# A change to a kernel

A Trainium2 kernel in raw Bass. Each change is traced through the code before it is run; then its result is given, and at the end why.

## The inputs

The reference program's inputs, by name, type and shape:

~~~text
x: float32 [4, 256, 512]
ctx_4096: float32 [4, 64, 512]
g_xattn: float32 [2]
g_ffn: float32 [2]
L0_xattn_Wq: float32 [512, 4096]
L0_xattn_bq: float32 [4096]
L0_xattn_Wkv: float32 [512, 2048]
L0_xattn_bkv: float32 [2048]
L0_xattn_Wo: float32 [4096, 512]
L0_xattn_bo: float32 [512]
L0_ffn_w_gate_up: float32 [2752, 512]
L0_ffn_w_down: float32 [512, 1376]
L1_xattn_Wq: float32 [512, 4096]
L1_xattn_Wk: float32 [512, 1024]
L1_xattn_Wv: float32 [512, 1024]
L1_xattn_Wo: float32 [4096, 512]
L1_xattn_q_norm_w: float32 [128]
L1_xattn_k_norm_w: float32 [128]
L1_ffn_base_W: float32 [512, 512]
L1_ffn_gate_W: float32 [28, 512]
L1_ffn_lora_A: float32 [28, 8, 512]
L1_ffn_lora_B: float32 [28, 512, 8]
~~~

## The kernel

This version passes the check below. Parts that the changes do not touch are left out, as marked.

~~~python
import math
import concourse.bass as bass
from concourse import mybir
from contextlib import ExitStack
F32 = mybir.dt.float32
F32R = mybir.dt.float32r
ALU = mybir.AluOpType
ACT = mybir.ActivationFunctionType
AX = mybir.AxisListType
PART = 128
BATCH, SEQ, HID = 4, 256, 512
CTX = 64
CH = HID // PART
NT = BATCH * SEQ // PART
HD = 128
NKV = 8
GH = 4
# ... lines 18 to 25 left out
KVW = CH * 2 * HD
QW = GH * HID
def f(ap):
    return ap.bitcast(F32)
# ... lines 30 to 44 left out
class LayerNorm:
    def __init__(self, k, sem):
        self.k = k
        self.stats, self.mv, self.ms, self.rstd, self.xn, self.turned, self.hi_done, self.split = (
            sem("ln_" + n) for n in ("stats", "mv", "ms", "rstd", "xn", "turned", "hi", "split"))
    def dve_stats(self, dve, c, t):
        k, m = self.k, NT * c + t
        dve.bn_stats(k.ln_st[:, t, :], k.x[:, t, :]).then_inc(self.stats, 1)
        dve.wait_ge(self.stats, m + 1)
        dve.bn_aggr(k.ln_mv[:, t, :], k.ln_st[:, t, :]).then_inc(self.mv, 1)
    def pool_rstd(self, pool, c, t):
        k, m = self.k, NT * c + t
        pool.wait_ge(self.mv, m + 1)
        pool.tensor_scalar(k.ln_rs[:, t:t + 1], k.ln_mv[:, t, 1:2], LN_EPS, float(HD) if c == 0 else 1.0, ALU.add, ALU.mult)
# ... lines 59 to 63 left out
    def act_norm(self, act, c, t):
        k, m = self.k, NT * c + t
        act.wait_ge(self.rstd, m + 1)
        if m >= 2:
            act.wait_ge(self.turned, m - 1)
        n = HID - 1 if c == 0 else HID
        act.activation(k.xn_tok[:, t % 2, 0:n], k.x[:, t, 0:n], ACT.Identity, bias=k.ln_nb[:, t:t + 1],
                       scale=k.ln_rs[:, t:t + 1]).then_inc(self.xn, 1)
    def pe_turn(self, pe, c, t, bank):
# ... lines 73 to 75 left out
            pe.wait_ge(self.split, m - 1)
        for i in range(CH):
            last = pe.transpose(bank[:, i * PART:(i + 1) * PART], k.xn_tok[:, t % 2, i * PART:(i + 1) * PART], k.ident[:, :])
        last.then_inc(self.turned, 1)
    def act_hi(self, act, c, t, bank):
        k, m = self.k, NT * c + t
        act.wait_ge(self.turned, m + 1)
        act.activation(k.xnT[0][:, :, t * PART:(t + 1) * PART], bank.rearrange("p (c q) -> p c q", c=CH),
                       ACT.Copy).then_inc(self.hi_done, 1)
    def dve_lo(self, dve, c, t, bank):
        k, m = self.k, NT * c + t
        dve.wait_ge(self.hi_done, m + 1)
# ... lines 88 to 94 stand in the diff
        sem("a0_" + n) for n in ("kv_in", "q_in", "o_in", "kv_hi", "q_hi", "o_hi", "kv_lo", "q_lo", "o_lo", "bias_in"))
    q_row_set, q_shifted = sem("a0_q_row_set"), sem("a0_q_shifted")
    prep_full, prep_hi, prep_free, s_full, nb_ready, p_exp, p_rec, p_ready, pt_full, pt_hi, pt_lo, o_full, x_done = (
        sem("a0_" + n) for n in ("prep_full", "prep_hi", "prep_free", "s_full", "nb", "p_exp", "p_rec",
                                 "p_ready", "pt_full", "pt_hi", "pt_lo", "o_full", "x_done"))
    OWN_PREP = {0: [("vw", 1, 0)], 1: [("vw", 2, 0)], 2: [("vw", 3, 0)], 3: [("vw", 0, 1)],
                4: [("vw", 1, 1)], 5: [("vw", 2, 1)], 6: [("vw", 3, 1)]}
    NEXT_PREP = {3: [("kv", 0)], 7: [("kv", 1)], 8: [("wk", 0), ("wk", 1), ("wk", 2)], 9: [("wk", 3), ("wk", 4), ("wk", 5)],
                 10: [("wk", 6), ("wk", 7), ("vw", 0, 0)]}
    ORDER = sum((OWN_PREP.get(s, []) + NEXT_PREP.get(s, []) for s in range(NT + 3)), [])
    LAST_ORDER = sum(OWN_PREP.values(), [])
# ... lines 106 to 112 stand in the diff
    wkv4 = [w[:, :].rearrange("p (c n) -> p c n", c=CH) for w in k.w_kv]
    ctx4 = [w[:, :].rearrange("p (c n) -> p c n", c=CH) for w in k.ctxT]
    raw_q4 = by_head(k.raw_q[:, :])
    s_bank, pt_bank, o_bank = [k.bank[3], k.bank[4]], k.bank[5], [k.bank[6], k.bank[7]]
    raw = {"kv": k.raw_kv, "q": k.raw_q, "o": k.raw_o}
    wts = {"kv": k.w_kv, "q": k.w_q, "o": k.w_o}
    width = {"kv": KVW, "q": QW, "o": QW}
    arrived, hi_of, lo_of = {"kv": kv_in, "q": q_in, "o": o_in}, {"kv": kv_hi, "q": q_hi, "o": o_hi}, {"kv": kv_lo, "q": q_lo, "o": o_lo}
    def place(base, fill, nxt=True):
        if base is None:
            at = slot = HEAD_ORDER.index(fill)
        else:
            i = (ORDER if nxt else LAST_ORDER).index(fill)
            at, slot = base + i, HEAD + i
# ... lines 127 to 136 left out
        return k.bank[t % 2]
    def spread(stat):
        return stat.unsqueeze(2).to_broadcast([PART, GH, CTX])
    def piece(kind, i):
        n = width[kind] // CONV[kind]
        return slice(i * n, (i + 1) * n)
    def bias_copy(eng):
        return eng.tensor_copy(k.bias[:, :], k.raw_kv[:, KVW:KVW + GH + 2])
    def q_last_row(eng):
        return eng.tensor_scalar(k.q_last[:, :].unsqueeze(2), raw_q4[:, :, LAST], -1.0, None, ALU.mult)
    def sync(sp):
        def weights(kind):
# ... lines 149 to 162 stand in the diff
                sp.dma_start(raw[kind][:, :], k.d["w0" + kind][bass.ts(g, PART), :]).then_inc(arrived[kind], 16)
        sp.wait_ge(kv_lo, NKV * CONV["kv"])
        k.ffn0_gate_up(sp, 0)
        sp.wait_ge(q_lo, NKV * CONV["q"])
        k.ffn0_down(sp, 0)
        sp.wait_ge(o_lo, NKV * CONV["o"])
        k.ffn0_down(sp, 1)
    def gpsimd(pool):
        def hi_piece(kind, i):
            s = piece(kind, i)
            return pool.tensor_copy(wts[kind][0][:, s], raw[kind][:, s]).then_inc(hi_of[kind], 1)
        def lo_piece(kind, g, i):
            s = piece(kind, i)
            pool.wait_ge(hi_of[kind], CONV[kind] * g + i + 1)
            pool.tensor_tensor(wts[kind][1][:, s], raw[kind][:, s], f(wts[kind][0][:, s]), ALU.subtract).then_inc(lo_of[kind], 1)
        def next_ready(g, t):
            if t == 0:
                pool.wait_ge(q_in, 16 * g + 16)
            elif 3 <= t < 6:
                pool.wait_ge(q_shifted, CONV["q"] * g + t - 2)
            elif t == 6:
                pool.wait_ge(q_shifted, CONV["q"] * g + GH)
                pool.wait_ge(o_in, 16 * g + 16)
                pool.wait_ge(prep_full, HEAD + FILLS * (g - 1) + ORDER.index(("vw", 0, 1)) + 1)
            elif t == 7:
                pool.wait_ge(prep_full, HEAD + FILLS * (g - 1) + ORDER.index(("vw", 3, 1)) + 1)
        def next_split(g, t):
            if t == 0:
                q_last_row(pool).then_inc(q_row_set, 1)
            elif 3 <= t < 7:
                hi_piece("q", t - 3)
                if t == 6:
                    hi_piece("o", 0)
                lo_piece("q", g, t - 3)
                if t == 6:
                    lo_piece("o", g, 0)
            elif t == 7:
                for h in range(1, GH):
                    hi_piece("o", h)
                for h in range(1, GH):
                    lo_piece("o", g, h)
        def split_kv(g, used):
            pool.wait_ge(kv_in, 16 * g + 16)
            pool.wait_ge(prep_free, used)
            pool.tensor_tensor(k.bias[:, :], k.raw_kv[:, KVW:KVW + GH + 2], k.zeros[:, :], ALU.add).then_inc(bias_in, 1)
            for i in range(CONV["kv"]):
                hi_piece("kv", i)
            for i in range(CONV["kv"]):
                lo_piece("kv", g, i)
        def body(g, nxt):
# ... lines 213 to 215 left out
            for t in range(NT):
# ... lines 217 to 220 left out
                pool.tensor_tensor(p, p, spread(k.rinv0[:, t % 4, :]), ALU.mult).then_inc(p_ready, 1)
                if nxt:
                    next_split(g + 1, t)
                elif t == 2:
                    k.ffn0_w_lo(pool, 0)
                elif t >= 3:
                    ln.pool_rstd(pool, 1, t - 3)
                if isinstance(g, int) and g == 0:
                    pool.tensor_tensor(k.x[:, t, :], k.x[:, t, :], k.gbo[:, :], ALU.add).then_inc(bo_added, 1)
        pool.memset(k.ident[:, :], 0.0).then_inc(ident0, 1)
        pool.memset(k.minus_half[:, :], -0.5)
        pool.memset(k.zeros[:, :], 0.0)
# ... lines 233 to 246 stand in the diff
        body(0, True)
        with pool.Fori(1, NKV - 1) as g:
# ... lines 249 to 276 stand in the diff
            if kind == "kv":
                j = fill[1]
                last = dve.scalar_tensor_tensor(
                    out=k.kvT[1][:, j, :], in0=bank[:, 0:BATCH * CTX], scalar=k.bias[:, GH + j:GH + j + 1],
                    in1=f(k.kvT[0][:, j, :]), op0=ALU.add, op1=ALU.subtract)
            elif kind == "wk":
                c, hp = divmod(fill[1], 2)
                last = dve.tensor_tensor(wk_view(k.WK[1], c, hp), wk_bank(bank), f(wk_view(k.WK[0], c, hp)), ALU.subtract)
            else:
                _, h, pr = fill
                r = slice(64 * (h % 2), 64 * (h % 2) + 64)
                for bp in range(2):
                    last = dve.tensor_tensor(k.VW[1][r, h // 2, 2 * pr + bp, :], bank[64 * bp:64 * bp + 64, :],
                                             f(k.VW[0][r, h // 2, 2 * pr + bp, :]), ALU.subtract)
            last.then_inc(prep_free, 1)
# ... lines 292 to 294 left out
        def x_add(g, t):
# ... lines 296 to 298 left out
            dve.scalar_tensor_tensor(out=k.x[:, t, :], in0=o_bank[t % 2], scalar=k.gate[:, 0:1],
                                     in1=k.x[:, t, :], op0=ALU.mult, op1=ALU.add).then_inc(x_done, 1)
        def body(g, nxt):
            base = HEAD + FILLS * g
            for s in range(NT + 3):
# ... lines 304 to 316 left out
                for fill in fills:
                    prep(base, fill, nxt)
                if 2 <= s < NT + 2:
                    t = s - 2
                    dve.wait_ge(pt_hi, n - 1)
                    dve.tensor_tensor(k.pT0[1][:, t % 2, :], pt_bank[:, 0:256], f(k.pT0[0][:, t % 2, :]),
                                      ALU.subtract).then_inc(pt_lo, 1)
                if not nxt and s == 1:
                    k.ffn0_w_hi(dve, 0)
                if not nxt and s >= 7:
                    ln.dve_lo(dve, 1, s - 7, ln_bank(s - 7))
            x_add(g, NT - 1)
        def stats(t):
            dve.wait_ge(in_x[t // 2], 16)
# ... lines 331 to 352 stand in the diff
            body(g, True)
        body(NKV - 1, False)
        ln.dve_lo(dve, 1, LN_TILES, ln_bank(LN_TILES))
    def scalar(act):
        def prep(base, fill, nxt=True):
            (at, bank), kind = place(base, fill, nxt), fill[0]
            act.wait_ge(prep_full, at + 1)
            if kind == "kv":
                j = fill[1]
                last = act.activation(k.kvT[0][:, j, :], bank[:, 0:BATCH * CTX], ACT.Identity,
                                      bias=k.bias[:, GH + j:GH + j + 1])
            elif kind == "wk":
                c, hp = divmod(fill[1], 2)
                last = act.activation(wk_view(k.WK[0], c, hp), wk_bank(bank), ACT.Copy)
            else:
                _, h, pr = fill
                r = slice(64 * (h % 2), 64 * (h % 2) + 64)
                for bp in range(2):
                    last = act.activation(k.VW[0][r, h // 2, 2 * pr + bp, :], bank[64 * bp:64 * bp + 64, :], ACT.Copy)
            last.then_inc(prep_hi, 1)
        def q_shift(g, h):
            if h == 0:
                act.wait_ge(q_row_set, g + 1)
                act.activation(raw_q4[:, :, LAST], k.bias[:, 0:GH].unsqueeze(2), ACT.Copy)
            act.activation(raw_q4[:, h, 0:HID - 1], raw_q4[:, h, 0:HID - 1], ACT.Identity,
                           bias=k.q_last[:, h:h + 1]).then_inc(q_shifted, 1)
        def body(g, nxt):
            base = HEAD + FILLS * g
            for s in range(NT + 3):
                n = NT * g + s
                for fill in steps_fills(s, nxt):
                    if fill[0] == "kv" and fill[1] == 0:
                        act.wait_ge(bias_in, g + 2)
                    prep(base, fill, nxt)
                if 2 <= s < NT + 2:
                    act.wait_ge(pt_full, n - 1)
                    act.activation(k.pT0[0][:, s % 2, :], pt_bank[:, 0:256], ACT.Copy).then_inc(pt_hi, 1)
                if s < NT:
                    act.wait_ge(nb_ready, n + 1)
                    for h in range(GH):
                        last = act.activation(k.p0[:, s % 4, h * CTX:(h + 1) * CTX],
                                              s_bank[s % 2][:, h * CTX:(h + 1) * CTX], ACT.Exp,
                                              bias=k.nb0[:, s % 2, h:h + 1], accum_out=k.sum0[:, s % 2, h:h + 1])
                    last.then_inc(p_exp, 1)
                if nxt and 3 <= s < 3 + GH:
                    q_shift(g + 1, s - 3)
                if not nxt and 5 <= s <= LN_TILES + 5:
# ... lines 400 to 420 stand in the diff
            body(g, True)
        body(NKV - 1, False)
    def tensor(pe):
        def prep(base, fill, g, nxt=True):
            (at, bank), kind = place(base, fill, nxt), fill[0]
            if not (isinstance(at, int) and at < 3):
# ... lines 427 to 442 stand in the diff
                               [w[:, 0, :] for w in k.kvT], True, True)
            else:
                _, h, pr = fill
                if (h, pr) == (0, 0):
                    pe.wait_ge(prep_free, place(base, ("kv", 1))[0] + 1)
                if pr == 0:
                    pe.wait_ge(o_lo, CONV["o"] * g + h + 1)
                last = mm3(pe, bank, [w[:, 1, pr * PART:(pr + 1) * PART] for w in k.kvT],
                           [w[:, h, :] for w in wo4], True, True)
            last.then_inc(prep_full, 1)
        def body(g, first, nxt):
            base = HEAD + FILLS * g
            for s in range(NT + 3):
                n = NT * g + s
                for fill in OWN_PREP.get(s, []):
                    prep(base, fill, g, nxt)
                for fill in NEXT_PREP.get(s, []) if nxt else []:
                    prep(base, fill, g + 1)
                if s < NT:
                    if s == 0:
                        pe.wait_ge(prep_free, base - 1)
# ... lines 464 to 466 left out
                    for c in range(CH):
                        last = mm3(pe, S, [w[:, c, s * PART:(s + 1) * PART] for w in k.xnT],
                                   [w[:, c, b, :, :] for w in k.WK], c == 0, c == CH - 1)
# ... lines 470 to 479 left out
                if s >= 3:
                    t = s - 3
                    pe.wait_ge(pt_lo, n - 2)
                    if t == 0:
                        pe.wait_ge(prep_free, place(base, ("vw", 3, 0), nxt)[0] + 1)
                    if t == 4:
                        pe.wait_ge(prep_free, place(base, ("vw", 3, 1), nxt)[0] + 1)
                    if not (first and t < 2):
                        pe.wait_ge(x_done, n - 4)
                    for hp in range(2):
                        last = mm3(pe, o_bank[t % 2], [w[:, t % 2, hp * PART:(hp + 1) * PART] for w in k.pT0],
                                   [w[:, hp, t // 2, :] for w in k.VW], hp == 0, hp == 1)
                    last.then_inc(o_full, 1)
                if not nxt and s == 6:
                    pe.wait_ge(prep_free, base + OWN)
                if not nxt and s >= 6:
                    ln.pe_turn(pe, 1, s - 6, ln_bank(s - 6))
        pe.wait_ge(ctx_lo, 1)
        prep(None, ("kv", 0), 0)
# ... lines 499 to 506 stand in the diff
        with pe.Fori(1, NKV - 1) as g:
            body(g, False, True)
        body(NKV - 1, False, False)
    run(nc, sync, gpsimd, vector, scalar, tensor)
def ffn0_buffers(k, scope, sb, pair):
    k.raw_gu1 = sb(scope, "raw_gu1", [CH * 2 * PART])
    k.w_gu = [k.w_kv, pair(scope, "w_gu1", [CH * 2 * PART])]
    k.w_dn = pair(scope, "w_dn", [IC, HID])
    k.hT = pair(scope, "hT", [IC, 512])
    k.f_tanh, k.f_a, k.f_h = (sb(scope, n, [2, 512]) for n in ("f_tanh", "f_a", "f_h"))
def ffn0_loads(k, sem):
    k.gu_in = [sem(f"f0_gu_in{n}") for n in range(2)]
    k.gu_wlo, k.dn_in, k.dn_lo = sem("f0_gu_wlo"), [sem(f"f0_dn_in{n}") for n in range(3)], sem("f0_dn_lo")
    k.DN = [(k.raw_q, 0, 4), (k.raw_o, 4, 8), (k.raw_q, 8, 11)]
    def gate_up(sp, n):
        i = n % IC
        w = CH * 2 * (ILAST if i == IC - 1 else PART)
        if n >= 2:
            sp.wait_ge(k.gu_wlo, n - 1)
        sp.dma_start((k.raw_gu1 if n % 2 else k.raw_kv)[:, 0:w], k.d["w_gu"][:, i * 1024:i * 1024 + w]).then_inc(k.gu_in[n % 2], 16)
# ... lines 527 to 529 left out
    def down(sp, j):
        raw, i0, i1 = k.DN[j]
        if j == 2:
            sp.wait_ge(k.dn_lo, 4)
        for rows, i, n in slices(i0, i1):
            src = k.d["w_down"][i * PART:i * PART + rows.stop * n, :].rearrange("(n p) c -> p n c", n=n)
            dst = raw[rows, (i - i0) * HID:(i - i0 + n) * HID].rearrange("p (n c) -> p n c", n=n)
            sp.dma_start(dst, src).then_inc(k.dn_in[j], 16)
    def chunk(n):
        w = CH * 2 * (ILAST if n % IC == IC - 1 else PART)
        hi, lo = k.w_gu[n % 2] if n else k.w_kv
        return (k.raw_gu1 if n % 2 else k.raw_kv)[:, 0:w], hi[:, 0:w], lo[:, 0:w]
    def w_hi(dve, n):
        raw, hi, _ = chunk(n)
        dve.wait_ge(k.gu_in[n % 2], 16 * (n // 2 + 1))
        dve.tensor_copy(hi, raw).then_inc(k.gu_whi, 1)
    def w_lo(eng, n):
        raw, hi, lo = chunk(n)
        eng.wait_ge(k.gu_whi, n + 1)
        eng.tensor_tensor(lo, raw, f(hi), ALU.subtract).then_inc(k.gu_wlo, 1)
    k.gu_whi = sem("f0_gu_whi")
    k.ffn0_gate_up, k.ffn0_down, k.ffn0_slices, k.ffn0_w_hi, k.ffn0_w_lo = gate_up, down, slices, w_hi, w_lo
def ffn0_phase(nc, k, sem, ln):
    gu_in, gu_wlo, dn_in, dn_lo, DN, dn_slices = k.gu_in, k.gu_wlo, k.dn_in, k.dn_lo, k.DN, k.ffn0_slices
    dn_hi = sem("f0_dn_hi")
    gu_full, tanh_done, a_done, h_done = sem("f0_gu_full"), sem("f0_tanh"), sem("f0_a"), sem("f0_h")
    h_hi, h_lo, o_full, x_done = sem("f0_h_hi"), sem("f0_h_lo"), sem("f0_o_full"), sem("f0_x_done")
    STEPS = [(half, i) for half in range(2) for i in range(IC)]
    raws = [k.raw_kv, k.raw_gu1]
# ... lines 559 to 569 left out
    with nc.Block() as block:
# ... lines 571 to 583 left out
        def _(pool):
            def dn(i):
                j, p = i // 4, slice(0, width(i))
                raw, i0, _ = DN[j]
                pool.wait_ge(dn_hi, j + 1)
                pool.tensor_tensor(k.w_dn[1][p, i, :], raw[p, (i - i0) * HID:(i - i0 + 1) * HID],
                                   f(k.w_dn[0][p, i, :]), ALU.subtract).then_inc(dn_lo, 1)
            for n, (half, i) in enumerate(STEPS):
# ... lines 592 to 599 left out
                pool.tensor_tensor(k.hT[1][p, i, :], k.f_h[p, n % 2, :], f(k.hT[0][p, i, :]), ALU.subtract).then_inc(h_lo, 1)
# ... lines 601 to 605 left out
        def _(dve):
            def dn(j):
                raw, i0, i1 = DN[j]
                dve.wait_ge(dn_in[j], 16 * len(dn_slices(i0, i1)))
                for rows, i, n in dn_slices(i0, i1):
                    last = dve.tensor_copy(k.w_dn[0][rows, i:i + n, :],
                                           raw[rows, (i - i0) * HID:(i - i0 + n) * HID].rearrange("p (n c) -> p n c", n=n))
# ... lines 613 to 615 left out
            for n, (half, i) in enumerate(STEPS):
# ... lines 617 to 623 left out
                dve.scalar_tensor_tensor(out=k.f_a[p, s, :], in0=k.f_tanh[p, s, :], scalar=1.0, in1=gate_bank[s][p, :],
                                         op0=ALU.add, op1=ALU.mult).then_inc(a_done, 1)
# ... lines 626 to 634 left out
                if i == IC - 1:
                    for j in range(4):
                        dve.wait_ge(o_full, 4 * half + j + 1)
                        t = 4 * half + j
                        dve.scalar_tensor_tensor(out=k.x[:, t, :], in0=o_bank[j][:, :], scalar=k.gate[:, 2:3],
                                                 in1=k.x[:, t, :], op0=ALU.mult, op1=ALU.add).then_inc(x_done, 1)
# ... lines 641 to 648 left out
        def _(act):
            def hi(n):
# ... lines 651 to 653 left out
                act.activation(k.hT[0][p, i, :], k.f_h[p, n % 2, :], ACT.Copy).then_inc(h_hi, 1)
            for n, (half, i) in enumerate(STEPS):
                p = slice(0, width(i))
                act.wait_ge(gu_full, n + 1)
                act.activation(k.f_tanh[p, n % 2, :], gate_bank[n % 2][p, :], ACT.Tanh, scale=0.5).then_inc(tanh_done, 1)
                hi(n)
                if ln_tiles(n - 1):
                    ln.act_norm(act, *ln_tiles(n - 1)[:2])
                if ln_tiles(n - 2):
                    ln.act_hi(act, *ln_tiles(n - 2))
            for j in range(2):
                ln.act_norm(act, 2, 4 + j)
# ... lines 666 to 668 left out
        def _(pe):
            for n, (half, i) in enumerate(STEPS):
# ... lines 671 to 674 left out
                wg = [v[:, 0:CH * 2 * w].rearrange("p (c n) -> p c n", c=CH) for v in k.w_gu[s]]
                for j, bank in enumerate((gate_bank[s], up_bank[s])):
                    for c in range(CH):
                        last = mm3(pe, bank[0:w, :], [v[:, c, j * w:(j + 1) * w] for v in wg],
                                   [v[:, c, half * 512:(half + 1) * 512] for v in k.xnT], c == 0, c == CH - 1)
# ... lines 680 to 698 left out
def attn1_loads(k, sem):
    k.a1_in = {kind: sem("a1_in_" + kind) for kind in ("kv", "q", "o")}
    raw = {"kv": k.raw_kv[:, 0:KVW], "q": k.raw_q[:, :], "o": k.raw_o[:, :]}
    def load(sp, kind):
        sp.dma_start(raw[kind], k.d["w1" + kind][0:PART, :]).then_inc(k.a1_in[kind], 16)
    def split_kv(dve):
        dve.wait_ge(k.a1_in["kv"], 16)
        dve.tensor_copy(k.w_kv[0][:, :], raw["kv"]).then_inc(k.a1_kv_whi, 2)
        dve.wait_ge(k.a1_kv_whi, 2)
        dve.tensor_tensor(k.w_kv[1][:, :], raw["kv"], f(k.w_kv[0][:, :]), ALU.subtract).then_inc(k.a1_kv_wlo, 2)
    k.a1_kv_whi, k.a1_kv_wlo = sem("a1_kv_whi"), sem("a1_kv_wlo")
    k.attn1_load, k.attn1_split_kv = load, split_kv
def attn1_buffers(k, scope, sb, pair):
    k.w_q, k.w_o = pair(scope, "w1q", [CH, GH * HD]), pair(scope, "w1o", [GH, HID])
# ... lines 713 to 722 left out
def attn1_phase(nc, k, sem, ln):
    def sems(*names):
        return [sem("a1_" + n) for n in names]
    q_whi, o_whi, q_wlo, o_wlo = sems("q_whi", "o_whi", "q_wlo", "o_wlo")
    kv_whi, kv_wlo = k.a1_kv_whi, k.a1_kv_wlo
    kv_full, kv_hi, kv_split, cx_full, cx_hi, cx_split = sems("kv_full", "kv_hi", "kv_split", "cx_full", "cx_hi", "cx_split")
# ... lines 729 to 736 left out
    CONV = {"kv": 2, "q": 4, "o": 4}
# ... lines 738 to 741 left out
    ctx4 = [w[:, :].rearrange("p (c n) -> p c n", c=CH) for w in k.ctxT]
    w_kv3 = [w[:, :].rearrange("p (c n) -> p c n", c=CH) for w in k.w_kv]
    flat = {"kv": k.w_kv,
            "q": [w[:, :, :].rearrange("p a b -> p (a b)") for w in k.w_q],
            "o": [w[:, :, :].rearrange("p a b -> p (a b)") for w in k.w_o]}
    cols = {"kv": CH * 2 * HD, "q": CH * GH * HD, "o": GH * HID}
    raw = {"kv": k.raw_kv, "q": k.raw_q, "o": k.raw_o}
    arrived = k.a1_in
    whi, wlo = {"kv": kv_whi, "q": q_whi, "o": o_whi}, {"kv": kv_wlo, "q": q_wlo, "o": o_wlo}
    def y_bank(b, kind, j=0):
# ... lines 752 to 754 left out
    def x_bank(b, kind, j=0):
# ... lines 756 to 772 left out
    def piece(kind, i):
        n = cols[kind] // CONV[kind]
        return slice(i * n, (i + 1) * n)
    def weights(kind, g, i):
        s = piece(kind, i)
        if kind == "kv" and isinstance(g, int) and g == NKV:
            c = slice(2 * i, 2 * i + 2)
            return k.raw_ag[:, c, :], k.w_ag[0][:, c, 0:LR + NEXP], k.w_ag[1][:, c, 0:LR + NEXP]
        return raw[kind][:, s], flat[kind][0][:, s], flat[kind][1][:, s]
    def pieces(g, b):
        return {1: [("o", g, i) for i in range(CONV["o"])],
                3: [("kv", g + 1, i) for i in range(CONV["kv"])] + [("q", g + 1, i) for i in range(CONV["q"])]}.get(b, [])
# ... lines 785 to 790 left out
    ffn1 = Ffn1(k, sem, ln, free={"kv": kv_wlo, "q": q_wlo, "exp": exp_done, "scores": s_full, "w_kv": kv_full,
                                  "turned": t_split, "x": x_added, "whi": kv_whi}, conv=CONV, units=UNITS)
    with nc.Block() as block:
        @block.sync
        def _(sp):
            with sp.Fori(1, NKV) as g:
                for kind, src in (("o", "w1o"), ("kv", "w1kv"), ("q", "w1q")):
                    sp.wait_ge(wlo[kind], g * CONV[kind])
                    sp.dma_start(raw[kind][:, 0:cols[kind]], k.d[src][bass.ts(g, PART), :]).then_inc(arrived[kind], 16)
            for kind in ("kv", "q", "o"):
                sp.wait_ge(wlo[kind], NKV * CONV[kind])
# ... lines 802 to 804 left out
        def _(pool):
            def p_scale(n, j):
# ... lines 807 to 809 left out
                pool.tensor_tensor(p, p, k.rinv[:, stat(j)].unsqueeze(2).to_broadcast([PART, 2, KEYS]),
                                   ALU.mult).then_inc(p_scaled_pool, 1)
            def body(g, first, nxt):
                for b in range(BATCH):
                    n = BATCH * g + b
                    pool.wait_ge(ssk_ready, n + 1)
                    pool.tensor_tensor(k.rk[:, :], k.ssk[:, :], k.rms_eps[:, 0:3], ALU.add).then_inc(rk_ms, 1)
# ... lines 817 to 821 left out
                    pool.tensor_tensor(k.rq[:, :], k.ssq[:, :], k.rms_eps[:, :], ALU.add).then_inc(rq_ms, 1)
# ... lines 823 to 834 left out
        def _(dve):
            def w_lo(kind, g, i):
                src, hi, lo = weights(kind, g, i)
                dve.wait_ge(whi[kind], CONV[kind] * g + i + 1)
                dve.tensor_tensor(lo, src, f(hi), ALU.subtract).then_inc(wlo[kind], 1)
            def t_lo(u, b, j):
# ... lines 841 to 843 left out
                if kt < 2:
                    last = dve.tensor_tensor(k.pT[1][:, kt, 2 * hp:2 * hp + 2, :], bank.rearrange("p (h q) -> p h q", h=2),
                                             f(k.pT[0][:, kt, 2 * hp:2 * hp + 2, :]), ALU.subtract)
                else:
                    for i in range(2):
                        last = dve.tensor_tensor(k.pT[0][halves[1 - i], 2, 2 * hp + i, :], bank[halves[i], 0:SEQ],
                                                 f(k.pT[0][halves[i], 2, 2 * hp + i, :]), ALU.subtract)
                last.then_inc(t_split, 1)
            def pv_lo(u, b, hp):
                dve.wait_ge(pv_hi, 2 * u + hp + 1)
                dve.tensor_tensor(k.oT[1][:, 2 * hp:2 * hp + 2, :],
                                  y_bank(b, "pv", hp)[:, :].rearrange("p (h q) -> p h q", h=2),
                                  f(k.oT[0][:, 2 * hp:2 * hp + 2, :]), ALU.subtract).then_inc(pv_split, 1)
            def x_add(u, b, j):
                t = 2 * ((b - 1) % BATCH) + j
                dve.wait_ge(d_full, 2 * u + j + 1)
                dve.scalar_tensor_tensor(out=k.x[:, t, :], in0=y_bank(b, "d", j)[:, :], scalar=k.gate[:, 1:2],
                                         in1=k.x[:, t, :], op0=ALU.mult, op1=ALU.add).then_inc(x_added, 1)
            def q_squares(n, hp):
                dve.wait_ge(q_copied, 2 * n + hp + 1)
                for i in range(4):
                    q = k.q_raw[:, hp, i * HD:(i + 1) * HD]
                    last = dve.tensor_tensor_reduce(k.dump[:, 4 * hp + i, :], q, q, 1.0, 0.0, ALU.mult, ALU.add,
# ... lines 867 to 869 left out
            def q_lo(n, b, hp):
                dve.wait_ge(qt_hi, 2 * n + hp + 1)
                dve.tensor_tensor(k.qT[1][:, 2 * hp:2 * hp + 2, :],
                                  x_bank(b, "q", hp)[:, :].rearrange("p (h q) -> p h q", h=2),
                                  f(k.qT[0][:, 2 * hp:2 * hp + 2, :]), ALU.subtract).then_inc(qt_split, 1)
# ... lines 875 to 893 left out
            def body(g, first, nxt):
                for b in range(BATCH):
                    n, prev = BATCH * g + b, not (first and b == 0)
                    u, conv = n - 1, pieces(g, b)
                    dve.wait_ge(kv_hi, n + 1)
                    bank = y_bank(b, "kv")[:, :].rearrange("p (t n) -> p t n", t=2)
                    dve.tensor_tensor(k.v[1][:, b, 0:2, :], bank[:, :, HD:2 * HD], f(k.v[0][:, b, 0:2, :]),
                                      ALU.subtract).then_inc(kv_split, 1)
# ... lines 902 to 904 left out
                    if b % 2 == 0:
                        dve.wait_ge(cx_hi, 2 * g + b // 2 + 1)
                        for i in range(2):
                            for half in (slice(0, 64), slice(64, PART)):
                                last = dve.tensor_tensor(k.v[1][half, b + i, 2, :],
                                                         y_bank(b, "cx")[64 * i:64 * i + 64, HD:2 * HD],
                                                         f(k.v[0][64 * i:64 * i + 64, b + i, 2, :]), ALU.subtract)
                        last.then_inc(cx_split, 1)
                    nk = 3 if b % 2 == 0 else 2
                    for i in range(nk):
                        last = dve.tensor_tensor_reduce(k.dump[:, 2 * GH + i, :], k.k_raw[:, i, :], k.k_raw[:, i, :], 1.0, 0.0,
                                                        ALU.mult, ALU.add, k.ssk[:, i:i + 1])
# ... lines 917 to 936 left out
                    last = dve.scalar_tensor_tensor(out=k.kT[1][:, b, CTX:KEYS], in0=bank[:, 0:SEQ], scalar=k.qkw[:, 0:1],
                                                    in1=f(k.kT[0][:, b, CTX:KEYS]), op0=ALU.mult, op1=ALU.subtract)
# ... lines 939 to 1015 left out
            dve.tensor_copy(flat["q"][0][:, :], raw["q"][:, :]).then_inc(whi["q"], CONV["q"])
            dve.wait_ge(whi["q"], CONV["q"])
            dve.tensor_tensor(flat["q"][1][:, :], raw["q"][:, :], f(flat["q"][0][:, :]),
                              ALU.subtract).then_inc(wlo["q"], CONV["q"])
# ... lines 1020 to 1024 left out
        def _(act):
# ... lines 1026 to 1035 left out
            def pv_evac(u, b, hp):
                act.wait_ge(pv_full, 2 * u + hp + 1)
                act.activation(k.oT[0][:, 2 * hp:2 * hp + 2, :],
                               y_bank(b, "pv", hp)[:, :].rearrange("p (h q) -> p h q", h=2), ACT.Copy).then_inc(pv_hi, 1)
            def q_copy(n, b, hp):
                act.wait_ge(q_full, 2 * n + hp + 1)
                act.activation(k.q_raw[:, hp, :], y_bank(b, "q", hp)[:, :], ACT.Copy).then_inc(q_copied, 1)
            def q_hi(n, b, hp):
                act.wait_ge(qt_full, 2 * n + hp + 1)
                act.activation(k.qT[0][:, 2 * hp:2 * hp + 2, :],
                               x_bank(b, "q", hp)[:, :].rearrange("p (h q) -> p h q", h=2), ACT.Copy).then_inc(qt_hi, 1)
            def exps(n, j):
                tile, hp = PAIRS[j]
                act.wait_ge(nb_ready, 4 * n + j + 1)
                for hh in range(2):
                    i = 2 * j + hh
                    last = act.activation(k.p1[:, tile, 2 * hp + hh, :], s_pair(j)[:, hh, :], ACT.Exp,
                                          bias=k.nb[:, i:i + 1], scale=k.rq[:, i:i + 1], accum_out=k.rs[:, i:i + 1])
                last.then_inc(exp_done, 1)
            def w_hi(kind, g, i):
                src, hi, _ = weights(kind, g, i)
                act.wait_ge(arrived[kind], 16 * g + 16)
                act.activation(hi, src, ACT.Copy).then_inc(whi[kind], 1)
            def body(g, first, nxt):
                for b in range(BATCH):
# ... lines 1061 to 1065 left out
                    act.activation(k.v[0][:, b, 0:2, :], bank[:, :, HD:2 * HD], ACT.Copy).then_inc(kv_hi, 1)
# ... lines 1067 to 1146 left out
        def _(pe):
# ... lines 1148 to 1215 left out
            def body(g, first, nxt):
                for b in range(BATCH):
                    n, prev = BATCH * g + b, not (first and b == 0)
                    u, deep = n - 1, not (first and b < 2)
                    late = ln_tiles(n)
                    if b == 0:
                        pe.wait_ge(kv_wlo, CONV["kv"] * (g + 1))
# ... lines 1223 to 1227 left out
                            last = mm3(pe, y_bank(b, "kv")[:, tile * 256:tile * 256 + 256],
                                       [w[:, c, t * PART:(t + 1) * PART] for w in k.xnT],
                                       [w[:, c, :] for w in w_kv3], c == 0, c == CH - 1)
# ... lines 1231 to 1245 left out
                    if b == 0:
                        pe.wait_ge(q_wlo, CONV["q"] * (g + 1))
# ... lines 1248 to 1272 left out
                    if prev:
                        if b == 1:
                            pe.wait_ge(o_wlo, CONV["o"] * (g + 1))
# ... lines 1276 to 1324 left out
def ffn1_loads(k, sem):
    k.f1_in = {"kv": k.a1_in["kv"], "q": k.a1_in["q"], "o": sem("f1_in_o")}
    def load(sp, kind):
        done = k.f1_in[kind]
        if kind == "kv":
            sp.dma_start(k.raw_kv[:, 0:CH * (LR + NEXP)], k.d["w_ag"]).then_inc(done, 16)
        elif kind == "q":
            sp.dma_start(k.raw_q[:, :], k.d["w_base"]).then_inc(done, 16)
        else:
            sp.dma_start(k.raw_o[:, 0:HID], k.d["w_b"][0:PART, :]).then_inc(done, 16)
            sp.dma_start(k.raw_o[0:LR - PART, HID:2 * HID], k.d["w_b"][PART:LR, :]).then_inc(done, 16)
# ... lines 1336 to 1356 left out
class Ffn1:
    def __init__(self, k, sem, ln, free, conv, units):
        self.k, self.ln, self.free, self.conv, self.units = k, ln, free, conv, units
        (self.b_hi, self.b_lo, self.pad, self.ag_full, self.ag_out, self.o_full, self.t_full, self.t_hi, self.t_lo,
         self.x_done, self.stored, self.route, self.t_gap, self.exp_done, self.hg_done, self.iota_set) = (
            sem("f1_" + n) for n in ("b_hi", "b_lo", "pad", "ag_full", "ag_out", "o_full", "t_full", "t_hi", "t_lo",
# ... lines 1363 to 1374 left out
    def pool_weights(self, pool):
        k, low = self.k, LR - PART
        pool.wait_ge(self.free["w_kv"], self.units)
# ... lines 1378 to 1381 left out
        pool.iota(k.iota_i, pattern=[[1, NEXP]], base=0, channel_multiplier=0).then_inc(self.iota_set, 1)
        pool.wait_ge(k.f1_in["o"], 32)
        pool.tensor_copy(k.w_b[0][:, 0, :], k.raw_o[:, 0:HID])
        pool.tensor_copy(k.w_b[0][0:low, 1, :], k.raw_o[0:low, HID:2 * HID]).then_inc(self.b_hi, 1)
        pool.wait_ge(self.b_hi, 1)
        pool.tensor_tensor(k.w_b[1][:, 0, :], k.raw_o[:, 0:HID], f(k.w_b[0][:, 0, :]), ALU.subtract)
        pool.tensor_tensor(k.w_b[1][0:low, 1, :], k.raw_o[0:low, HID:2 * HID], f(k.w_b[0][0:low, 1, :]),
                           ALU.subtract).then_inc(self.b_lo, 1)
# ... lines 1390 to 1396 left out
    def dve_top(self, dve, s):
# ... lines 1398 to 1401 left out
        dve.tensor_scalar(k.gap[u], k.top[u][:, 1:2], k.top[u][:, 0:1], None, ALU.subtract).then_inc(self.t_gap, 1)
        self.link(dve, dve.max_index(k.idx[u], k.top[u], logits))
        self.link(dve, dve.tensor_copy(k.idxf[u], k.idx[u][:, 0:2]))
    def dve_gates(self, dve, s):
# ... lines 1406 to 1416 left out
        dve.tensor_tensor(k.hg[:, u, :].rearrange("p (e r) -> p e r", r=RANK),
                          k.ag[:, u, 0:LR].rearrange("p (e r) -> p e r", r=RANK),
                          k.gm[u].unsqueeze(2).to_broadcast([PART, NEXP, RANK]), ALU.mult).then_inc(self.hg_done, 1)
    def dve_hgT(self, dve, s):
# ... lines 1421 to 1423 left out
        dve.tensor_tensor(k.hgT[1][0:low, u, 1, :], self.t_bank[0:low, PART:2 * PART], f(k.hgT[0][0:low, u, 1, :]),
                          ALU.subtract).then_inc(self.t_lo, 1)
    def dve_out(self, dve, t):
        k = self.k
        dve.wait_ge(self.o_full, t + 1)
        dve.scalar_tensor_tensor(out=k.x[:, t, :], in0=self.o_bank[t % 3], scalar=k.gate[:, 3:4], in1=k.x[:, t, :],
                                 op0=ALU.mult, op1=ALU.add).then_inc(self.x_done, 1)
    def act_ag(self, act, s):
# ... lines 1432 to 1435 left out
        act.activation(k.ag[:, s % 2, :], self.ag_bank[:, 0:256], ACT.Copy).then_inc(self.ag_out, 1)
# ... lines 1437 to 1440 left out
    def act_hgT(self, act, s):
# ... lines 1442 to 1444 left out
        act.activation(k.hgT[0][0:low, u, 1, :], self.t_bank[0:low, PART:2 * PART], ACT.Copy).then_inc(self.t_hi, 1)
# ... lines 1446 to 1487 left out
def build(nc, d, out):
    k = Kernel()
    k.d = d
    with ExitStack() as stack:
        def sem(name):
            return stack.enter_context(nc.semaphore(name))
# ... lines 1494 to 1498 left out
        k.ctxT = pair(stack, "ctxT", [CH * BATCH * CTX])
# ... lines 1500 to 1502 left out
        k.gate_raw, k.gate = sb(stack, "gate_raw", [4]), sb(stack, "gate", [4])
        k.normw, k.qkw = sb(stack, "normw", [2]), sb(stack, "qkw", [1])
        k.raw_q, k.raw_o = sb(stack, "raw_q", [GH * HID]), sb(stack, "raw_o", [GH * HID])
        k.raw_kv = sb(stack, "raw_kv", [CH * 2 * HD + GH + 2])
# ... lines 1507 to 1511 left out
        k.w_kv = pair(stack, "w_kv", [KVW])
        k.xn_tok = sb(stack, "xn_tok", [2, HID])
        ln = LayerNorm(k, sem)
        ffn0_loads(k, sem)
        attn1_loads(k, sem)
        ffn1_loads(k, sem)
        with ExitStack() as scope:
            k.bo, k.gbo = sb(scope, "bo", [HID]), sb(scope, "gbo", [HID])
            k.w_q, k.w_o = pair(scope, "w0q", [QW]), pair(scope, "w0o", [QW])
            k.bias, k.q_last, k.zeros = sb(scope, "bias", [GH + 2]), sb(scope, "q_last", [GH]), sb(scope, "zeros", [GH + 2])
# ... lines 1522 to 1528 left out
            attn0_phase(nc, k, sem, ln)
        with ExitStack() as scope:
            ffn0_buffers(k, scope, sb, pair)
            ffn0_phase(nc, k, sem, ln)
        with ExitStack() as scope:
            attn1_buffers(k, scope, sb, pair)
            ffn1_views(k)
            attn1_phase(nc, k, sem, ln)
# ... lines 1537 to 1589 left out
~~~

## The check

Each version is built for the chip and then run in the instruction-level simulator with its race detector on. The run must end, and the outputs must be finite and agree with the reference within bounds. A version can fail by a data race, a semaphore race, a deadlock, NaN or inf, wrong values, a read of memory that it has not written, or a refusal by the build. The simulator fills memory that was never written with NaN and refuses most reads of bytes that still belong to an earlier tile.

## Change 1, to the kernel above

~~~diff
--- before.py
+++ after.py
@@ -88,7 +88,7 @@
         dve.tensor_tensor(k.xnT[1][:, :, t * PART:(t + 1) * PART], bank.rearrange("p (c q) -> p c q", c=CH),
                           f(k.xnT[0][:, :, t * PART:(t + 1) * PART]), ALU.subtract).then_inc(self.split, 1)
 def attn0_phase(nc, k, sem, ln):
-    in_ctx, in_x, in_small = sem("in_ctx"), [sem(f"in_x{t}") for t in range(4)], sem("in_small")
+    in_ctx, in_x, in_small, in_bo = sem("in_ctx"), [sem(f"in_x{t}") for t in range(4)], sem("in_small"), sem("in_bo")
     ident0, ident, gates, gbo_done, ctx_hi, ctx_lo, xn_one, bo_added = (
         sem(n) for n in ("ident0", "ident", "gates", "gbo", "ctx_hi", "ctx_lo", "xn_one", "bo_added"))
     kv_in, q_in, o_in, kv_hi, q_hi, o_hi, kv_lo, q_lo, o_lo, bias_in = (
@@ -106,7 +106,8 @@
     FILLS, OWN = len(ORDER), len(LAST_ORDER)
     HEAD = FILLS - OWN
     LN_TILES = 4
-    HEAD_ORDER = [("kv", 0), ("kv", 1)] + [("wk", j) for j in range(8)] + [("vw", 0, 0)]
+    HEAD_WK = [("wk", 2 * c + hp) for hp in range(2) for c in range(CH)]
+    HEAD_ORDER = [("kv", 0), ("kv", 1)] + HEAD_WK + [("vw", 0, 0)]
     CONV = {"kv": 2, "q": 4, "o": 4}
     LAST = slice(HID - 1, HID)
     wq4, wo4 = [by_head(w[:, :]) for w in k.w_q], [by_head(w[:, :]) for w in k.w_o]
@@ -149,14 +150,14 @@
             sp.dma_start(raw[kind][:, :], k.d["w0" + kind][0:PART, :]).then_inc(arrived[kind], 16)
         sp.dma_start(k.xn_tok[:, :, :].rearrange("p a b -> p (a b)"), k.d["ctxT"]).then_inc(in_ctx, 16)
         weights("kv")
+        weights("q")
         sp.dma_start(k.gate_raw[:, :], k.d["gates"].to_broadcast([PART, 4])).then_inc(in_small, 16)
-        sp.dma_start(k.bo[:, :], k.d["bo"].to_broadcast([PART, HID])).then_inc(in_small, 16)
         sp.dma_start(k.normw[:, :], k.d["normw"]).then_inc(in_small, 16)
-        weights("q")
         for i in range(4):
             sp.dma_start(k.x[:, 2 * i:2 * i + 2, :],
                          k.d["x"][i * 256:(i + 1) * 256, :].rearrange("(t p) c -> p t c", p=PART)).then_inc(in_x[i], 16)
         weights("o")
+        sp.dma_start(k.bo[:, :], k.d["bo"].to_broadcast([PART, HID])).then_inc(in_bo, 16)
         with sp.Fori(1, NKV) as g:
             for kind in ("kv", "q", "o"):
                 sp.wait_ge(lo_of[kind], g * CONV[kind])
@@ -233,14 +234,16 @@
         pool.wait_ge(ident0, 1)
         pool.affine_select(out=k.ident[:, :], in_=k.ident[:, :], compare_op=ALU.not_equal, fill=1.0,
                            base=0, pattern=[[-1, PART]], channel_multiplier=1).then_inc(ident, 1)
-        pool.wait_ge(ctx_hi, 1)
-        pool.tensor_tensor(k.ctxT[1][:, :], k.xn_tok[:, :, :].rearrange("p a b -> p (a b)"), f(k.ctxT[0][:, :]),
-                           ALU.subtract).then_inc(ctx_lo, 1)
         pool.wait_ge(ctx_lo, 1)
         pool.memset(k.xn_tok[:, :, LAST], SCALE).then_inc(xn_one, 1)
         for t in range(NT):
             ln.pool_rstd(pool, 0, t)
-        for i in range(CONV["o"]):
+            if t == 5:
+                pool.wait_ge(o_in, 16)
+                hi_piece("o", 0)
+                lo_piece("o", 0, 0)
+        for i in range(1, CONV["o"]):
+            hi_piece("o", i)
             lo_piece("o", 0, i)
         pool.wait_ge(gbo_done, 1)
         pool.wait_ge(ln.xn, NT)
@@ -249,28 +252,23 @@
             body(g, True)
         body(NKV - 1, False)
     def vector(dve):
-        def head_kv():
-            dve.wait_ge(kv_in, 16)
-            bias_copy(dve).then_inc(bias_in, 1)
-            dve.tensor_copy(k.w_kv[0][:, :], k.raw_kv[:, 0:KVW]).then_inc(kv_hi, CONV["kv"])
-            dve.wait_ge(kv_hi, CONV["kv"])
-            dve.tensor_tensor(k.w_kv[1][:, :], k.raw_kv[:, 0:KVW], f(k.w_kv[0][:, :]), ALU.subtract).then_inc(kv_lo, CONV["kv"])
-        def head_q():
+        def head_kv_lo(i):
+            p = piece("kv", i)
+            dve.wait_ge(kv_hi, i + 1)
+            dve.tensor_tensor(k.w_kv[1][:, p], k.raw_kv[:, p], f(k.w_kv[0][:, p]), ALU.subtract).then_inc(kv_lo, 1)
+        def head_q_row():
             dve.wait_ge(q_in, 16)
             q_last_row(dve).then_inc(q_row_set, 1)
             dve.wait_ge(q_row_set, 1)
             dve.wait_ge(bias_in, 1)
             dve.tensor_copy(raw_q4[:, :, LAST], k.bias[:, 0:GH].unsqueeze(2))
-            for h in range(GH):
-                last = dve.tensor_scalar(raw_q4[:, h, 0:HID - 1], raw_q4[:, h, 0:HID - 1], k.q_last[:, h:h + 1], None, ALU.add)
-            last.then_inc(q_shifted, CONV["q"])
-            dve.wait_ge(q_shifted, CONV["q"])
-            dve.tensor_copy(k.w_q[0][:, :], k.raw_q[:, :]).then_inc(q_hi, CONV["q"])
-            dve.wait_ge(q_hi, CONV["q"])
-            dve.tensor_tensor(k.w_q[1][:, :], k.raw_q[:, :], f(k.w_q[0][:, :]), ALU.subtract).then_inc(q_lo, CONV["q"])
-        def head_o_hi():
-            dve.wait_ge(o_in, 16)
-            dve.tensor_copy(k.w_o[0][:, :], k.raw_o[:, :]).then_inc(o_hi, CONV["o"])
+        def head_q_shift(h):
+            dve.tensor_scalar(raw_q4[:, h, 0:HID - 1], raw_q4[:, h, 0:HID - 1], k.q_last[:, h:h + 1], None,
+                              ALU.add).then_inc(q_shifted, 1)
+        def head_q_lo(h):
+            p = piece("q", h)
+            dve.wait_ge(q_hi, h + 1)
+            dve.tensor_tensor(k.w_q[1][:, p], k.raw_q[:, p], f(k.w_q[0][:, p]), ALU.subtract).then_inc(q_lo, 1)
         def prep(base, fill, nxt=True):
             (at, bank), kind = place(base, fill, nxt), fill[0]
             dve.wait_ge(prep_hi, at + 1)
@@ -331,22 +329,33 @@
             ln.dve_stats(dve, 0, t)
         dve.wait_ge(in_ctx, 16)
         dve.tensor_copy(k.ctxT[0][:, :], k.xn_tok[:, :, :].rearrange("p a b -> p (a b)")).then_inc(ctx_hi, 1)
-        head_kv()
-        head_q()
-        dve.wait_ge(in_small, 48)
+        dve.wait_ge(ctx_hi, 1)
+        dve.tensor_tensor(k.ctxT[1][:, :], k.xn_tok[:, :, :].rearrange("p a b -> p (a b)"), f(k.ctxT[0][:, :]),
+                          ALU.subtract).then_inc(ctx_lo, 1)
+        dve.wait_ge(kv_in, 16)
+        bias_copy(dve).then_inc(bias_in, 1)
+        for i in range(CONV["kv"]):
+            head_kv_lo(i)
+        head_q_row()
+        for h in range(3):
+            head_q_shift(h)
+        head_q_lo(0)
+        head_q_shift(3)
+        head_q_lo(1)
+        prep(None, ("kv", 0))
+        stats(0)
+        head_q_lo(2)
+        head_q_lo(3)
+        stats(1)
+        prep(None, ("kv", 1))
+        dve.wait_ge(in_small, 32)
         dve.scalar_tensor_tensor(out=k.qkw[:, :], in0=k.normw[:, 0:1], scalar=float(HD) ** 0.5, in1=k.normw[:, 1:2],
                                  op0=ALU.mult, op1=ALU.mult)
-        prep(None, ("kv", 0))
-        prep(None, ("kv", 1))
-        for t in range(3):
-            stats(t)
         for t in range(NT):
-            if t + 3 < NT:
-                stats(t + 3)
+            prep(None, HEAD_WK[t])
+            if t + 2 < NT:
+                stats(t + 2)
             ln.dve_lo(dve, 0, t, head_bank(t))
-            prep(None, ("wk", t))
-            if t == 5:
-                head_o_hi()
         prep(None, ("vw", 0, 0))
         body(0, True)
         with dve.Fori(1, NKV - 1) as g:
@@ -400,21 +409,34 @@
                     ln.act_norm(act, 1, s - 5)
                 if not nxt and s >= 6:
                     ln.act_hi(act, 1, s - 6, ln_bank(s - 6))
-        act.wait_ge(in_small, 48)
-        act.activation(k.gate[:, :], k.gate_raw[:, :], ACT.Tanh).then_inc(gates, 1)
-        act.wait_ge(gates, 1)
-        act.activation(k.gbo[:, :], k.bo[:, :], ACT.Copy, scale=k.gate[:, 0:1]).then_inc(gbo_done, 1)
-        act.wait_ge(bias_in, 1)
-        prep(None, ("kv", 0))
+        def head_hi(kind, i):
+            p = piece(kind, i)
+            act.activation(wts[kind][0][:, p], raw[kind][:, p], ACT.Copy).then_inc(hi_of[kind], 1)
+        def head_q_hi(h):
+            act.wait_ge(q_shifted, h + 1)
+            head_hi("q", h)
+        act.wait_ge(kv_in, 16)
+        for i in range(CONV["kv"]):
+            head_hi("kv", i)
+        for h in range(GH):
+            head_q_hi(h)
+            if h == 1:
+                act.wait_ge(bias_in, 1)
+                prep(None, ("kv", 0))
         prep(None, ("kv", 1))
         act.wait_ge(xn_one, 1)
-        ln.act_norm(act, 0, 0)
-        ln.act_norm(act, 0, 1)
         for t in range(NT):
+            prep(None, HEAD_WK[t])
+            for late in ((0, 1) if t == 0 else (t + 1,)):
+                if late < NT:
+                    ln.act_norm(act, 0, late)
             ln.act_hi(act, 0, t, head_bank(t))
-            prep(None, ("wk", t))
-            if t + 2 < NT:
-                ln.act_norm(act, 0, t + 2)
+            if t == 3:
+                act.wait_ge(in_small, 32)
+                act.activation(k.gate[:, :], k.gate_raw[:, :], ACT.Tanh).then_inc(gates, 1)
+        act.wait_ge(gates, 1)
+        act.wait_ge(in_bo, 16)
+        act.activation(k.gbo[:, :], k.bo[:, :], ACT.Copy, scale=k.gate[:, 0:1]).then_inc(gbo_done, 1)
         prep(None, ("vw", 0, 0))
         body(0, True)
         with act.Fori(1, NKV - 1) as g:
@@ -427,16 +449,21 @@
                 pe.wait_ge(prep_free, at - 2)
             if kind == "kv":
                 j = fill[1]
-                if j == 0:
+                if j == 0 and base is not None:
                     pe.wait_ge(kv_lo, CONV["kv"] * (g + 1))
                 for c in range(CH):
+                    if j == 0 and base is None and c % 2 == 0:
+                        pe.wait_ge(kv_lo, c // 2 + 1)
                     last = mm3(pe, bank[:, 0:BATCH * CTX], [w[:, c, j * HD:(j + 1) * HD] for w in wkv4],
                                [w[:, c, :] for w in ctx4], c == 0, c == CH - 1)
             elif kind == "wk":
                 c, hp = divmod(fill[1], 2)
                 if fill[1] == 0:
                     pe.wait_ge(prep_free, place(base, ("kv", 0))[0] + 1)
-                    pe.wait_ge(q_lo, CONV["q"] * (g + 1))
+                    if base is not None:
+                        pe.wait_ge(q_lo, CONV["q"] * (g + 1))
+                if base is None and c == 0:
+                    pe.wait_ge(q_lo, 2 * hp + 2)
                 for h in range(2):
                     last = mm3(pe, bank[:, h * 256:(h + 1) * 256],
                                [w[:, 2 * hp + h, c * PART:(c + 1) * PART] for w in wq4],
@@ -499,8 +526,8 @@
         prep(None, ("kv", 1), 0)
         pe.wait_ge(ident, 1)
         for t in range(NT):
+            prep(None, HEAD_WK[t], 0)
             ln.pe_turn(pe, 0, t, head_bank(t))
-            prep(None, ("wk", t), 0)
         prep(None, ("vw", 0, 0), 0)
         pe.wait_ge(ln.split, NT)
         body(0, True, True)
~~~

### Trace

**Step 1. The hunks in order.**
- Hunk 1 adds semaphore `in_bo`.
- Hunk 2 replaces the `wk` part of `HEAD_ORDER` with `HEAD_WK`, changing the index `at` and slot of seven of the eight head `wk` fills.
- Hunk 3 reorders the head DMAs: `q` moves earlier, `bo` goes last on `in_bo`, and `in_small` now totals 32.
- Hunk 4 (Pool) drops the `ctxT[1]` subtraction and takes over the `w_o` hi pieces (`o_hi`), interleaved with lo pieces; piece 0 comes after `pool_rstd` 5.
- Hunk 5 (DVE) cuts the head helpers into pieces and drops the DVE hi copies.
- Hunk 6 (DVE) gives the new head order, with `ctxT[1]` now on DVE.
- Hunk 7 (ACT) adds the `kv` and `q` hi pieces and moves the gate and `gbo`.
- Hunk 8 (PE) uses finer `kv_lo` and `q_lo` waits.
- Hunk 9 (PE) puts each `wk` fill ahead of its transpose.

**Step 2. DMA counts.** `in_small` gets gates and normw, 16 + 16 = 32. DVE and ACT both wait 32, so each needs both full counts; the Trainium skill's DMA page says only the full count means landed. `bo` is alone on `in_bo`, and `act.wait_ge(in_bo, 16)` precedes the `gbo` read. No printed line still waits for 48.

**Step 3. Context split.** Can `xn_tok` be overwritten while the context is still read? DVE copies to `ctxT[0]` (`ctx_hi` 1), waits 1, subtracts (`ctx_lo` 1). Pool's `memset(k.xn_tok[:, :, LAST], SCALE)` follows `ctx_lo` 1, and ACT's norms follow `xn_one` 1. Both reads are finished by then. PE's `wait_ge(ctx_lo, 1)` covers both halves of `ctxT`.

**Step 4. The kv split.** `KVW` is 4·2·128 = 1024, so a piece is 512 columns, which is two chunks c of 256. ACT waits `kv_in` 16 and writes hi 0 and 1. `head_kv_lo(i)` waits `kv_hi` i+1 and increments `kv_lo`. PE at c=0 waits `kv_lo` 1 and at c=2 waits 2, matching `c // 2 + 1`. Fill `("kv", 1)` has no wait, but follows on the same queue. The bias copy reads columns 1024 on and comes before the lo pieces on DVE's FIFO, so SP's reload, which waits `kv_lo` 2, follows it. ACT reads `k.bias` after `bias_in` 1.

**Step 5. The q split.** `head_q_row` waits `q_in`, writes `q_last` (`q_row_set` 1, waited), waits `bias_in`, then writes column 511 of each head. Does ACT read that column too early? The copy has no increment, but `head_q_shift(h)` follows it on DVE, whose queue is strict FIFO by the Trainium skill's PSUM page, and ACT waits `q_shifted` h+1. The shift writes 0:511 only, so the two writes are disjoint. `head_q_lo(h)` waits `q_hi` h+1, which follows shift h, so the DVE read after its own write goes through a semaphore. A piece is 512 columns, head h.

PE: `HEAD_WK` is 0, 2, 4, 6, 1, 3, 5, 7. Fill 0 (c=0, hp=0) waits `q_lo` 2, heads 0 and 1. Fill 1 (c=0, hp=1) comes fifth and waits 4, heads 2 and 3. Fills with c=1..3 follow their own hp's c=0 fill, so none reads an unsplit head.

**Step 6. Semaphores with two incrementing engines.** `q_hi` now has ACT in the head and Pool later. Can Pool's increments for g=1 meet DVE's waits for 1..4? Pool reaches them after `q_in` 32, which needs SP's `wait_ge(q_lo, 4)`, reached after DVE's last `q_hi` wait. `kv_hi` is the same through `kv_in` 32 and `kv_lo` 2. `q_shifted` passes from DVE to ACT: ACT's `q_shift(1, 0)` waits `q_row_set` 2, set by Pool after `q_in` 32. `o_hi` and `o_lo` belong to Pool alone. The hand-overs are ordered.

**Step 7. Head deadlock, before the loop.** ACT runs kv hi 0, 1; q hi 0, 1; prep kv0; q hi 2, 3; prep kv1. DVE runs kv lo 0, 1; shifts 0, 1, 2; q lo 0; shift 3; q lo 1; prep kv0; stats 0; q lo 2, 3; stats 1; prep kv1. All four shifts need at most `q_hi` 1, which needs shift 0. q lo 2 and 3 need q hi 2 and 3, after ACT's prep kv0, which needs PE and `bias_in` 1, given by DVE's bias copy, already past. SP issues its loads without a wait before `Fori`. No cycle here.

**Step 8. The loop.** `at` is 2+t.
- t=0: PE fill wk0 (`prep_free` 1, `q_lo` 2), then turn 0, which needs norm 0. ACT does prep wk0, norms 0 and 1, hi 0. Norms 0 and 1 need stats 0 and 1, done before the loop. DVE does prep wk0, stats 2, lo 0.
- t=1: PE at=3 waits `prep_free` 1. ACT's norm 2 waits `turned` 1 and `rstd` 3; stats 2 was issued at DVE's t=0, needing `prep_hi` 3 and `in_x[1]` 16.
- t=4: PE at=6 waits `prep_free` 4, wk1st and wk2nd included, freed by DVE at t=1. Turn 4 waits `split` 3, given at DVE's t=2. Norm 5 needs stats 5, issued at DVE's t=3.
- t=7: at=9 waits `prep_free` 7, freed at t=4; ACT has no late norm.

Pool pauses after rstd 5 only for `o_in`, a DMA nothing blocks. No cycle appears.

**Step 9. PSUM banks.** Does moving the fill before the transpose bring two users into one bank? `place` and `head_bank` are partly left out (127 to 136). Fills wait `prep_free` at-2, so fill at-3 is drained, and transposes wait `split` m-1, so tile m-2 is drained. Both waits are per stream and do not depend on which stream goes first. The index `at` is consecutive in the new order on all engines, since each uses `HEAD_ORDER.index`. The exact bank numbers cannot be read off the printed lines.

**Step 10. The o split and vw.** Pool's hi piece 0 follows `o_in` 16, and lo 0 waits `o_hi` 1. PE's `("vw", 0, 0)` waits `o_lo` 1, piece 0, which is head 0, and `prep_free` 2 for kv1. Later vw fills wait h+1, matching pieces 1..3, each hi then lo. The reload of `raw_o` waits `o_lo` 4.

**Step 11. Gate and body entry.** The Tanh runs at ACT's t=3 after `in_small` 32; `gbo` waits `gates` and `in_bo`. Pool adds `gbo` after `gbo_done`. DVE's `x_add` reads `k.gate`; lines 296 to 298 are out, but DVE has waited on later ACT increments by then. PE's body waits `prep_free` base-1 = 10 (`HEAD` = 18-7 = 11), covering all eight wk fills.

**Step 12. Operand legality.** ACT Copy from SBUF into a rounded weight and Pool `tensor_copy` into `wts` are both forms used elsewhere in the printed code, with no PSUM operand for Pool. The change adds one more semaphore, `in_bo`.

**Step 13. Weighing.** No fault was found. The riskiest new access is ACT's `head_hi("q", h)` reading column 511 that DVE wrote without an increment; `act.wait_ge(q_shifted, h + 1)` closes it by DVE's FIFO order. The residue is the unseen bank mapping. The forecast is a pass.

Verdict before the run: it passes the check (chance of passing: 88 in 100).

### Result

The version passed the check. It also gave the right result on a Trainium2 chip.

## Why change 1 passed

A near version failed with a data race:

~~~text
RaceCondition: Single-core race (core 0)
WRITE(raw_kv) without proper synchronization with prior op READ(raw_kv) which is Activation instruction #3, but this WRITE is only synchronized with Activation instructions through #2. The current op is SDMA packets on HWDGE queue of SP (qSPDynamicHW) engines 0,1,2,3,4,5,6,7,8,9,10,11,12,13,14,15 (#11 on engine 0).
Prior Instruction I-923 : ACT Activation out=[dt.float32@bias_set:[[6, 128], [1, 6]]] in=[dt.float32@raw_kv_set+1024:[[1030, 128], [1, 6]], 0, 1, 0] func=ActivationFunctionType.Copy  update:S[a0_bias_in]++1
[cut]
~~~

From that version to this one:

~~~diff
--- before.py
+++ after.py
@@ -333,4 +333,6 @@
         dve.tensor_tensor(k.ctxT[1][:, :], k.xn_tok[:, :, :].rearrange("p a b -> p (a b)"), f(k.ctxT[0][:, :]),
                           ALU.subtract).then_inc(ctx_lo, 1)
+        dve.wait_ge(kv_in, 16)
+        bias_copy(dve).then_inc(bias_in, 1)
         for i in range(CONV["kv"]):
             head_kv_lo(i)
@@ -417,5 +419,4 @@
         for i in range(CONV["kv"]):
             head_hi("kv", i)
-        act.activation(k.bias[:, :], k.raw_kv[:, KVW:KVW + GH + 2], ACT.Copy).then_inc(bias_in, 1)
         for h in range(GH):
             head_q_hi(h)
~~~

The easiest place to break was the head read of `k.raw_kv[:, KVW:KVW + GH + 2]` before SP reloads `raw_kv`. SP's only guard for that reload is `sp.wait_ge(lo_of[kind], g * CONV[kind])`, at g=1 `kv_lo` 2 (code).

In this version `bias_copy(dve)` is issued on DVE before `head_kv_lo(0)` and `head_kv_lo(1)`. The second lo piece brings `kv_lo` to 2. VectorE's queue is strict FIFO (skill page), so the copy is ordered before the increments SP waits for. The kernel before the change had the same order inside `head_kv()`.

The near version issued the copy on ACT after both kv hi pieces. DVE's lo pieces wait only for `kv_hi` 1 and 2, which the first two Activation instructions give. So `kv_lo` 2 covers ACT through #2 and not the copy, #3. The message says exactly this: prior op #3, synchronized through #2, with a reading instruction that updates `a0_bias_in`. No wait on `a0_bias_in` is printed in SP's code. The deciding rule comes from the code's waits and the message: an increment on a compute instruction covers the compute that stands before it on its own queue and what that queue has waited for, not another queue's work that it has not waited for.

ACT's own kv hi reads stay covered, since each lo piece waits for its hi piece. The given result also reports a correct run on the chip.

The trace in hindsight. Step 4 decided it: the bias copy "comes before the lo pieces on DVE's FIFO, so SP's reload, which waits `kv_lo` 2, follows it". The near version's message confirms that this was the live risk, although step 13 named column 511 of the q rows as the riskiest access.

Step 1 is false: "seven of the eight head `wk` fills". `HEAD_WK` is 0, 2, 4, 6, 1, 3, 5, 7, so fills 0 and 7 keep their place and six change. Nothing later rests on it.

Step 9 rested on left-out lines for the bank numbers; the pass settles that doubt for the simulator, and the chip run gave right values. Step 11 left lines unseen before `x_add`; the result shows no race there.

To carry over. When a head-stage copy out of a reloaded buffer moves between engines, check that the semaphore guarding the reload is incremented after that copy, on a compute instruction of its own queue or through a wait on it.
